# A change to a kernel

A Trainium2 kernel in raw Bass. Each change is traced through the code before it is run; then its result is given, and at the end why.

## The inputs

From the reference program:

~~~python
kernel_name = 'mk_hybrid_d1_jaxref_r8_b0eea7'
~~~

The reference program's inputs, by name, type and shape:

~~~text
L0_attn_a_x: float32 [4, 1024, 128]
L0_attn_a_Wv: float32 [128, 256]
L0_attn_a_bv: float32 [256]
L0_attn_a_Wg: float32 [128, 256]
L0_attn_a_bg: float32 [256]
L0_attn_a_Win: float32 [128, 128]
L0_attn_a_bin_: float32 [128]
L0_attn_a_Wout: float32 [256, 128]
L0_attn_a_bout: float32 [128]
L0_attn_a_g_qq: float32 [128]
L0_attn_a_b_qq: float32 [128]
L0_attn_a_g_qk: float32 [128]
L0_attn_a_b_qk: float32 [128]
L0_attn_a_g_lq: float32 [128]
L0_attn_a_b_lq: float32 [128]
L0_attn_a_g_lk: float32 [128]
L0_attn_a_b_lk: float32 [128]
L0_attn_b_q_w: float32 [16, 64, 128]
L0_attn_b_q_b: float32 [16, 1, 64]
L0_attn_b_k_w: float32 [16, 64, 128]
L0_attn_b_k_b: float32 [16, 1, 64]
L0_attn_b_v_w: float32 [16, 64, 128]
L0_attn_b_v_b: float32 [16, 1, 64]
L0_attn_b_l_w: float32 [128, 1024]
L0_attn_b_l_b: float32 [1, 128]
L0_ffn_Wr: float32 [128, 8]
L0_ffn_W1: float32 [8, 128, 512]
L0_ffn_b1: float32 [8, 512]
L0_ffn_W2: float32 [8, 512, 128]
L0_ffn_b2: float32 [8, 128]
~~~

## The kernel

This version passes the check below. Parts that the changes do not touch are left out, as marked.

~~~python
from contextlib import ExitStack
import concourse.bass as bass
from concourse import mybir
F32 = mybir.dt.float32
F32R = mybir.dt.float32r
BF16 = mybir.dt.bfloat16
U32 = mybir.dt.uint32
I32 = mybir.dt.int32
ALU = mybir.AluOpType
ACT = mybir.ActivationFunctionType
X_AXIS = mybir.AxisListType.X
P = 128
B = 4
S = 1024
T = S // P
HALF = 512
GROUP = 32
INNER = 256
EH = INNER // P
E = 8
CAP = int(S / E * 1.25)
HID = 512
HC = HID // P
SLOTS = E * CAP
ST = SLOTS // P
HEADS = 16
HD = 64
PAIRS = HEADS // 2
EPS = 1e-5
NEWTON = 3
SKIPPED = float(4 * B * SLOTS)
WQ, WK, LO, WV, BQ, BK, BV, WCOLS = 0, P, 2 * P, 4 * P, 5 * P, 5 * P + 1, 5 * P + 2, 6 * P + 2
def bass_hybrid(nc, x, wv, bv, wg, win, wout, bout, cols_a, wr, w1, b1, w2, b2, wqkv, bqk, bvv, wl, bl, out):
    with ExitStack() as keep:
        def sb(name, shape, dt=F32, stack=keep):
            return stack.enter_context(nc.sbuf_tensor(name, shape, dt))
        def sem(name):
            return keep.enter_context(nc.semaphore(name))
        bank = keep.enter_context(nc.psum_tensor("bank", [P, 8, HALF], F32))
        xres = sb("xres", [P, B * T, P])
        xhat = sb("xhat", [P, T, P])
        xhat_r = sb("xhat_r", [P, T, P])
        xT = sb("xT", [P, S])
        xT_hi = sb("xT_hi", [P, S], F32R)
        xT_lo = sb("xT_lo", [P, S], F32R)
# ... lines 46 to 59 left out
        before = sb("before", [P, P], BF16)
# ... lines 61 to 66 left out
        xslots = nc.dram_tensor("xslots", [B * SLOTS, P], F32, kind="Internal").ap()
        wpairs = nc.dram_tensor("wpairs", [PAIRS * P, WCOLS], F32, kind="Internal").ap()
        yslots = nc.dram_tensor("yslots", [B * SLOTS, P], F32, kind="Internal").ap()
# ... lines 70 to 83 left out
        ln_tr = sem("ln_tr")
        ln_xT = sem("ln_xT")
        ln_hi = sem("ln_hi")
# ... lines 87 to 89 left out
        a_xs, a_gs, a_v, a_lkt, a_usq = sem("a_xs"), sem("a_gs"), sem("a_v"), sem("a_lkt"), sem("a_usq")
        a_feat, a_vbias, a_u, a_at = sem("a_feat"), sem("a_vbias"), sem("a_u"), sem("a_at")
        a_state, a_gated, a_res = sem("a_state"), sem("a_gated"), sem("a_res")
        f_lg, f_pos, f_str, f_h, f_y, f_ytr = (sem(n) for n in ("f_lg", "f_pos", "f_str", "f_h", "f_y", "f_ytr"))
        f_sub, f_exp, f_m, f_idx = sem("f_sub"), sem("f_exp"), sem("f_m"), sem("f_idx")
        f_xs, f_ha, f_hd, f_ya, f_ys = (sem(n) for n in ("f_xs", "f_ha", "f_hd", "f_ya", "f_ys"))
# ... lines 96 to 99 left out
        c_proj, c_hi, c_pev = (sem(n) for n in ("c_proj", "c_hi", "c_pev"))
# ... lines 101 to 104 left out
        def hold(engine, s, value):
            engine.wait_ge(s, value)
            engine.sem_inc(waits, 1)
        class Steps:
            def __init__(self, engine, s):
                self.engine, self.sem, self.n = engine, s, 0
            def wait(self):
                self.engine.wait_ge(self.sem, self.n)
            def done(self, ins):
                self.n = self.n + 1
                ins.then_inc(self.sem, 1)
            def then(self, ins):
                self.done(ins)
                self.wait()
# ... lines 119 to 129 left out
        LN_ROUTE, LN_MAIN = 0, 5
        def norms_vector(v, step, norms, m=None):
            def row_tile(b, t):
                return xres[:, bass.ds(b * T + t, 1), :].rearrange("p a c -> p (a c)")
# ... lines 134 to 146 left out
            for _ in range(NEWTON):
                step.then(nc.vector.tensor_tensor(z, y, y, ALU.mult))
                step.then(nc.vector.tensor_tensor(z, z, half_var[:, 0:w], ALU.mult))
                step.then(nc.vector.scalar_tensor_tensor(out=y, in0=z, scalar=1.5, in1=y, op0=ALU.add, op1=ALU.mult))
            if m is not None:
                hold(v, f_ld, 16 * m)
            for i, (n, b, xh) in enumerate(norms):
                if not (isinstance(n, int) and n == 1):
                    v.wait_ge(ln_tr, (n - 1) * T)
                for t in range(T):
                    c = i * T + t
                    nc.vector.tensor_scalar(xh[:, t, :], row_tile(b, t), meanvar[:, c, 0:1], rstd[:, c:c + 1],
                                            ALU.subtract, ALU.mult).then_inc(ln_xhat, 1)
        def bias_vector(v, step, n, b, bias):
            xb = xres[:, bass.ds(b * T, T), :]
            v.wait_ge(ln_xhat, (n + 1) * T)
            step.done(nc.vector.tensor_tensor(xb, xb, bias[:].unsqueeze(1).to_broadcast([P, T, P]), ALU.add))
        def xT_scalar(a, n):
            for h in range(2):
                c = slice(h * HALF, (h + 1) * HALF)
                a.wait_ge(ln_tr, n * T + 4 * (h + 1))
                nc.scalar.activation(xT[:, c], bank[:, LN_MAIN + h, :], ACT.Copy).then_inc(ln_xT, 1)
                a.wait_ge(ln_xT, 2 * n + h + 1)
                nc.scalar.activation(xT_hi[:, c], xT[:, c], ACT.Copy).then_inc(ln_hi, 1)
        def xT_lo_vector(v, n):
            for h in range(2):
                c = slice(h * HALF, (h + 1) * HALF)
                v.wait_ge(ln_hi, n + h + 2)
                nc.vector.tensor_tensor(xT_lo[:, c], xT[:, c], xT_hi[:, c].bitcast(F32), ALU.subtract).then_inc(ln_lo, 1)
        def ln_tensor(pe, n, xh, bk):
            for t in range(T):
                pe.wait_ge(ln_xhat, n * T + t + 1)
                nc.tensor.transpose(bank[:, bk + t // 4, (t % 4) * P:(t % 4 + 1) * P], xh[:, t, :], ident[:]).then_inc(ln_tr, 1)
        def ln_scalar(a, n, dst, bk):
            for h in range(2):
                a.wait_ge(ln_tr, n * T + 4 * (h + 1))
                nc.scalar.activation(dst[:, h * HALF:(h + 1) * HALF], bank[:, bk + h, :], ACT.Copy).then_inc(ln_xT, 1)
        def cols(i, n=P):
            return slice(i * n, (i + 1) * n)
        stage_f = keep
        def small(name, dt=F32):
            return sb(name, [P, T, E], dt, stack=stage_f)
# ... lines 189 to 207 left out
        THIRD_A, THIRD_C = 4, 1
        TR = [(2, 0, 4), (3, 4, 8), (4, 8, ST)]
        def over_e(t):
            return t.unsqueeze(2).to_broadcast([P, T, E])
        def logits_tensor(pe, m, n):
            pe.wait_ge(ln_xT, 2 * n + 2)
            for t in range(T):
                ins = nc.tensor.matmul(bank[:, 0, t * E:(t + 1) * E], xT_r[:, cols(t)], wr_sb[:], start=True, stop=True)
            ins.then_inc(f_lg, 1)
        def positions(pe, m):
            pe.wait_ge(f_m, m + 1)
            pos = bank[:, 1, 0:T * E].rearrange("p (t e) -> p t e", e=E)
            nc.tensor.matmul(bank[:, 1, 0:T * E], before[:], chosen[:].rearrange("p t e -> p (t e)"), start=True, stop=False)
            for t in range(T - 1):
                ins = nc.tensor.matmul(pos[:, t + 1:T, :], ones[:], chosen[:, t:t + 1, :].to_broadcast([P, T - 1 - t, E]),
                                       start=False, stop=(t == T - 2))
            ins.then_inc(f_pos, 1)
        def slots_tensor(pe, m, third):
            pe.wait_ge(f_ld, 16 * (m + 1))
            for bk, lo, hi in TR[:2] + [(third, *TR[2][1:])]:
                for i in range(lo, hi):
                    nc.tensor.transpose(bank[:, bk, cols(i - lo)], slots_sb[:, i, :], ident[:]).then_inc(f_str, 1)
        def experts_tensor(pe, m, beside, residual=None):
            def up(e):
                if e >= 2:
                    pe.wait_ge(f_ha, E * m + e - 1)
                for c in range(HC):
                    ins = nc.tensor.matmul(bank[:, 2 + 2 * (e % 2) + c // 2, cols(c % 2, CAP)], w1_sb[:, e, cols(c)],
                                           xsT[:, cols(e, CAP)], start=True, stop=True)
                    if c % 2:
                        ins.then_inc(f_h, 1)
            def down(e):
                if e == 0 and residual:
                    pe.wait_ge(*residual)
                pe.wait_ge(f_ha, E * m + e + 1)
                if e >= 2:
                    pe.wait_ge(f_ya, E * m + e - 1)
                for c in range(HC):
                    ins = nc.tensor.matmul(bank[:, 6 + e % 2, 0:CAP], w2_sb[:, e, c, :], hT[:, e % 2, c, :],
                                           start=(c == 0), stop=(c == HC - 1))
                ins.then_inc(f_y, 1)
            pe.wait_ge(f_xs, 3 * m + 2)
            up(0)
            for e in range(1, E):
                if e == 1:
                    pe.wait_ge(f_xs, 3 * (m + 1))
                up(e)
                down(e - 1)
                beside(e)
            down(E - 1)
            pe.wait_ge(f_ya, E * (m + 1))
            for bk, lo, hi in TR:
                for i in range(lo, hi):
                    nc.tensor.transpose(bank[:, bk, cols(i - lo)], yT[:, cols(i)], ident[:]).then_inc(f_ytr, 1)
        def behind_tensor(pe, m, n, residual, with_experts=True):
            def beside(e):
                if e == 3:
                    ln_tensor(pe, n, xhat_r, LN_ROUTE)
                if e == 4:
                    logits_tensor(pe, m, n)
                if e == 7:
                    positions(pe, m)
            if with_experts:
                experts_tensor(pe, m - 1, beside, residual)
            else:
                pe.wait_ge(*residual)
                for e in (3, 4, 7):
                    beside(e)
            ln_tensor(pe, n + 1, xhat, LN_MAIN)
        def last_behind_tensor(pe, m, n, residual):
            def beside(e):
                if e == 1:
                    positions(pe, m)
            pe.wait_ge(f_xs, 3 * m)
            ln_tensor(pe, n, xhat_r, LN_ROUTE)
            logits_tensor(pe, m, n)
            experts_tensor(pe, m - 1, beside, residual)
        def probs_scalar(a, m):
            a.wait_ge(f_sub, m + 1)
            nc.scalar.activation(ex[:], lg[:], ACT.Exp).then_inc(f_exp, 1)
        def behind_scalar(a, m, n, third, with_experts=True):
            def beside(e):
                if e == 3:
                    ln_scalar(a, n, xT_r, LN_ROUTE)
                if e == 5:
                    probs_scalar(a, m)
            if with_experts:
                slots_scalar(a, m - 1, third)
                experts_scalar(a, m - 1, beside)
            else:
                for e in (3, 5):
                    beside(e)
            xT_scalar(a, n + 1)
        def last_behind_scalar(a, m, n):
            slots_scalar(a, m - 1, THIRD_C)
            ln_scalar(a, n, xT_r, LN_ROUTE)
            probs_scalar(a, m)
            experts_scalar(a, m - 1, lambda e: None)
        def slots_scalar(a, m, third):
            for bk, lo, hi in TR[:2] + [(third, *TR[2][1:])]:
                a.wait_ge(f_str, ST * m + hi)
                nc.scalar.activation(xsT[:, lo * P:hi * P], bank[:, bk, 0:(hi - lo) * P], ACT.Copy).then_inc(f_xs, 1)
        def experts_scalar(a, m, beside):
            def hidden(e):
                if e >= 2:
                    a.wait_ge(f_y, E * m + e - 1)
                for c in range(HC):
                    if c % 2 == 0:
                        a.wait_ge(f_h, 2 * E * m + 2 * e + c // 2 + 1)
                    ins = nc.scalar.activation(hT[:, e % 2, c, :], bank[:, 2 + 2 * (e % 2) + c // 2, cols(c % 2, CAP)],
                                               ACT.Relu, bias=b1_sb[:, e * HC + c:e * HC + c + 1])
                ins.then_inc(f_ha, 1)
            def answer(e):
                a.wait_ge(f_y, E * m + e + 1)
                nc.scalar.activation(yT[:, cols(e, CAP)], bank[:, 6 + e % 2, 0:CAP], ACT.Identity,
                                     bias=b2_sb[:, e:e + 1]).then_inc(f_ya, 1)
            hidden(0)
            for e in range(1, E):
                hidden(e)
                answer(e - 1)
                beside(e)
            answer(E - 1)
            for bk, lo, hi in TR:
                a.wait_ge(f_ytr, ST * m + hi)
                nc.scalar.activation(slots_sb[:, lo:hi, :], bank[:, bk, 0:(hi - lo) * P].rearrange("p (t c) -> p t c", c=P),
                                     ACT.Copy).then_inc(f_ys, 1)
        def route_vector(v, step, m, b):
            v.wait_ge(f_lg, m + 1)
            logits = bank[:, 0, 0:T * E].rearrange("p (t e) -> p t e", e=E)
            step.then(nc.vector.tensor_reduce(nmax[:], logits, X_AXIS, ALU.max))
            nc.vector.tensor_tensor(lg[:], logits, over_e(nmax[:]), ALU.subtract).then_inc(f_sub, 1)
            v.wait_ge(f_exp, m + 1)
            step.then(nc.vector.tensor_reduce(rsum[:], ex[:], X_AXIS, ALU.add))
            step.then(nc.vector.reciprocal(rinv[:], rsum[:]))
            step.then(nc.vector.tensor_tensor(pr[:], ex[:], over_e(rinv[:]), ALU.mult))
# ... lines 343 to 370 left out
        ROUTE_STEPS = 4 + 5 + 1 + 5 + 3 + 4 + 3
        def norm_steps(rows):
            return rows * T + 5 + 3 * NEWTON
        def combine_tiles(v, step, m, b, k, tiles):
            if k == 0 and tiles[0] == 0:
                step.then(nc.vector.tensor_copy(wtok[:].rearrange("p k t -> p (k t)"),
                                                wtok_ring[:, bass.ds(b, 1), :].rearrange("p a c -> p (a c)")))
            if tiles[0] == 0:
                hold(v, f_ga[k], 16 * T * m)
            if k == 1 and tiles[0] == 0:
                hold(v, f_comb, 2 * T * m + T)
            for t in tiles:
                xr = xres[:, bass.ds(b * T + t, 1), :].rearrange("p a c -> p (a c)")
                nc.vector.scalar_tensor_tensor(out=xr, in0=yg[:, k, t, :], scalar=wtok[:, k, t:t + 1], in1=xr,
                                               op0=ALU.mult, op1=ALU.add).then_inc(f_comb, 1)
        def combine_vector(v, step, m, b):
            for k in range(2):
                combine_tiles(v, step, m, b, k, range(T))
            hold(v, f_comb, 2 * T * (m + 1))
        def scatter(p, m):
            hold(p, f_idx, m + 1)
            for k in range(2):
                for t in range(T):
                    nc.gpsimd.indirect_dma_start(out=xslots[:, :], out_offset=bass.IndirectOffsetOnAxis(ap=row_s[:, k, t:t + 1], axis=0),
                                                 in_=xhat_r[:, t, :], in_offset=None,
                                                 bounds_check=B * SLOTS - 1, oob_is_err=False).then_inc(f_sc, 16)
        def gather(p, step, m, b):
            hold(p, f_comb, 2 * T * m)
            step.then(nc.gpsimd.tensor_copy(row_g[:].rearrange("p k t -> p (k t)"),
                                            row_ring[:, bass.ds(b, 1), :].rearrange("p a c -> p (a c)")))
            hold(p, f_st, 16 * (m + 1))
            for k in range(2):
                for t in range(T):
                    nc.gpsimd.indirect_dma_start(out=yg[:, k, t, :], out_offset=None, in_=yslots[:, :],
                                                 in_offset=bass.IndirectOffsetOnAxis(ap=row_g[:, k, t:t + 1], axis=0),
                                                 bounds_check=B * SLOTS - 1, oob_is_err=False).then_inc(f_ga[k], 16)
        def load_slots(sp, m, b):
            hold(sp, f_st, 16 * m)
            hold(sp, f_sc, 256 * m)
            sp.dma_start(slots_sb[:], xslots[bass.ds(b * SLOTS, SLOTS), :].rearrange("(i p) c -> p i c", p=P)).then_inc(f_ld, 16)
        def store_slots(sp, m, b):
            hold(sp, f_ys, 3 * (m + 1))
            sp.dma_start(yslots[bass.ds(b * SLOTS, SLOTS), :].rearrange("(i p) c -> p i c", p=P), slots_sb[:]).then_inc(f_st, 16)
        stage_a = ExitStack()
        wa_sb = sb("wa_sb", [P, P + 2 * INNER], stack=stage_a)
        wa_hi, wa_lo = (sb(n, [P, P + 2 * INNER], F32R, stack=stage_a) for n in ("wa_hi", "wa_lo"))
        WG, WVA = P, P + INNER
        w_raw = [sb(f"w_raw{i}", [P, LO], stack=stage_a) for i in range(2)]
        w_parts = [sb(f"w_parts{i}", [P, WCOLS], F32R, stack=stage_a) for i in range(2)]
        wout_sb = sb("wout_sb", [P, EH, P], stack=stage_a)
        bv_sb = sb("bv_sb", [P, INNER], stack=stage_a)
        ca = sb("ca", [P, 11], stack=stage_a)
        m_quad = sb("m_quad", [P, P], stack=stage_a)
        m_lin = sb("m_lin", [P, P], stack=stage_a)
        base = sb("base", [P, S], stack=stage_a)
        qqT, qkT, lqT, lkT = (sb(n, [P, S], stack=stage_a) for n in ("qqT", "qkT", "lqT", "lkT"))
        gateT = sb("gateT", [P, EH, S], stack=stage_a)
        vact = sb("vact", [P, T, INNER], stack=stage_a)
        lk = sb("lk", [P, T, P], stack=stage_a)
        relu_m = sb("relu_m", [P, S], stack=stage_a)
        attnT = sb("attnT", [P, S], stack=stage_a)
        state = sb("state", [P, T, INNER], stack=stage_a)
        KV_BANK = [2, 2, 3, 3, 4, 4, 5]
        def a_tensor(pe, r, n, with_experts=True):
            if not (isinstance(r, int) and r <= 2):
                pe.wait_ge(f_ys, 3 * (r - 1))
            for h in range(2):
                pe.wait_ge(ln_hi, n + h + 2)
                x_hi, x_lo, o = xT_hi[:, cols(h, HALF)], xT_lo[:, cols(h, HALF)], bank[:, 2 + h, :]
                nc.tensor.matmul(o, wa_hi[:, 0:P], x_hi, start=True, stop=False)
                nc.tensor.matmul(o, wa_lo[:, 0:P], x_hi, start=False, stop=False)
                pe.wait_ge(ln_lo, n + h + 2)
                nc.tensor.matmul(o, wa_hi[:, 0:P], x_lo, start=False, stop=True).then_inc(a_xproj, 1)
            for e in range(EH):
                c = slice(WG + e * P, WG + (e + 1) * P)
                for h in range(2):
                    x_hi, x_lo, o = xT_hi[:, cols(h, HALF)], xT_lo[:, cols(h, HALF)], bank[:, 4 + 2 * e + h, :]
                    nc.tensor.matmul(o, wa_hi[:, c], x_hi, start=True, stop=False)
                    nc.tensor.matmul(o, wa_lo[:, c], x_hi, start=False, stop=False)
                    nc.tensor.matmul(o, wa_hi[:, c], x_lo, start=False, stop=True).then_inc(a_gproj, 1)
            pe.wait_ge(f_idx, r)
            for t in range(T):
                if t == 4:
                    pe.wait_ge(a_xs, 2 * r + 2)
                x_hi, x_lo, o = xT_hi[:, cols(t)], xT_lo[:, cols(t)], bank[:, t // 2, cols(t % 2, INNER)]
                nc.tensor.matmul(o, x_hi, wa_hi[:, WVA:], start=True, stop=False)
                nc.tensor.matmul(o, x_hi, wa_lo[:, WVA:], start=False, stop=False)
                nc.tensor.matmul(o, x_lo, wa_hi[:, WVA:], start=False, stop=True).then_inc(a_vproj, 1)
            pe.wait_ge(a_gs, 4 * r + 2)
            pe.wait_ge(a_feat, 4 * r + 1)
            for t in range(T):
                nc.tensor.transpose(bank[:, 4 + t // 4, cols(t % 4)], lkT[:, cols(t)], ident[:]).then_inc(a_lktr, 1)
            pe.wait_ge(a_gs, 4 * r + 4)
            pe.wait_ge(a_feat, 4 * r + 3)
            for t in range(T):
                nc.tensor.matmul(bank[:, 6 + t // 4, cols(t % 4)], qkT[:, cols(t)], qqT[:, cols(t)],
                                 start=True, stop=True).then_inc(a_sq, 1)
            pe.wait_ge(a_feat, 4 * r + 4)
            pe.wait_ge(a_vbias, 4 * r + 2)
            for t in range(T):
                nc.tensor.matmul(bank[:, t // 4, cols(t % 4)], lkT[:, cols(t)], lqT[:, cols(t)],
                                 start=True, stop=True).then_inc(a_sl, 1)
            pe.wait_ge(a_v, 4 * r + 4)
            pe.wait_ge(a_lkt, 2 * r + 2)
            for t in range(T - 1):
                nc.tensor.matmul(bank[:, KV_BANK[t], cols(t % 2, INNER)], lk[:, t, :], vact[:, t, :],
                                 start=True, stop=True).then_inc(a_kv, 1)
            pe.wait_ge(a_at, 2 * r + 2)
            for e in range(EH):
                for t in range(T):
                    o = bank[:, (6 if e == 0 else 0) + t // 4, cols(t % 4)]
                    ins = nc.tensor.matmul(o, vact[:, t, cols(e)], attnT[:, cols(t)], start=True, stop=(t == 0))
                    if t > 0:
                        if e == 0:
                            pe.wait_ge(a_state, 7 * r + t)
                        ins = nc.tensor.matmul(o, state[:, t, cols(e)], lqT[:, cols(t)], start=False, stop=True)
                    ins.then_inc(a_o, 1)
            if with_experts:
                pe.wait_ge(a_state, 7 * (r + 1))
                slots_tensor(pe, r - 1, THIRD_A)
            pe.wait_ge(a_gated, 4 * r + 4)
            for t in range(T):
                for e in range(EH):
                    ins = nc.tensor.matmul(bank[:, 6 + t // 4, cols(t % 4)], gateT[:, e, cols(t)], wout_sb[:, e, :],
                                           start=(e == 0), stop=(e == EH - 1))
                ins.then_inc(a_out, 1)
        def a_scalar(a, r):
            for h in range(2):
                a.wait_ge(a_xproj, 2 * r + h + 1)
                nc.scalar.activation(base[:, cols(h, HALF)], bank[:, 2 + h, :], ACT.Silu, bias=ca[:, 2:3]).then_inc(a_xs, 1)
            for e in range(EH):
                for h in range(2):
                    a.wait_ge(a_gproj, 4 * r + 2 * e + h + 1)
                    nc.scalar.activation(gateT[:, e, cols(h, HALF)], bank[:, 4 + 2 * e + h, :], ACT.Silu,
                                         bias=ca[:, e:e + 1]).then_inc(a_gs, 1)
            for k in range(4):
                a.wait_ge(a_vbias, 4 * r + k + 1)
                nc.scalar.activation(vact[:, 2 * k:2 * k + 2, :], vact[:, 2 * k:2 * k + 2, :], ACT.Silu).then_inc(a_v, 1)
            for h in range(2):
                a.wait_ge(a_lktr, T * r + 4 * (h + 1))
                nc.scalar.activation(lk[:, 4 * h:4 * h + 4, :], bank[:, 4 + h, :].rearrange("p (t c) -> p t c", c=P),
                                     ACT.Copy).then_inc(a_lkt, 1)
            for h in range(2):
                a.wait_ge(a_u, 2 * r + h + 1)
                nc.scalar.activation(relu_m[:, cols(h, HALF)], relu_m[:, cols(h, HALF)], ACT.Square).then_inc(a_usq, 1)
        def split_vector(v, step, b):
            for i in range(2):
                v.wait_ge(load_w[i], 64 * (b + 1))
                raw, hi, lo = w_raw[i][:, 0:LO], w_parts[i][:, 0:LO], w_parts[i][:, LO:2 * LO]
                bq = w_parts[i][:, BQ:BQ + 1].bitcast(F32)
                step.done(nc.vector.tensor_scalar(w_raw[i][:, WQ:WQ + P], w_raw[i][:, WQ:WQ + P], HD ** -0.5, None, ALU.mult))
                step.then(nc.vector.tensor_scalar(bq, bq, HD ** -0.5, None, ALU.mult))
                step.then(nc.vector.tensor_copy(hi, raw))
                nc.vector.tensor_tensor(lo, raw, hi.bitcast(F32), ALU.subtract).then_inc(w_split, 1)
        def split_loads(sp, b):
            for i in range(2):
                biases, pair = w_parts[i][:, BQ:].bitcast(F32), 2 * b + i
                sp.dma_start(w_raw[i][:], wqkv[:, pair, 0:LO]).then_inc(load_w[i], 16)
                sp.dma_start(w_parts[i][:, WV:WV + P].bitcast(F32), wqkv[:, pair, LO:]).then_inc(load_w[i], 16)
                sp.dma_start(biases[:, 0:2], bqk[:, pair, :]).then_inc(load_w[i], 16)
                sp.dma_start(biases[:, 2:], bvv[pair, :].partition_broadcast(P)).then_inc(load_w[i], 16)
        def split_stores(sp, b):
            for i in range(2):
                pair = 2 * b + i
                sp.wait_ge(w_split, pair + 1)
                sp.dma_start(wpairs[pair * P:(pair + 1) * P, :], w_parts[i][:].bitcast(F32)).then_inc(w_stored, 16)
        def a_vector(v, step, r, n, b):
            xT_lo_vector(v, n)
            bias_vector(v, step, n, b, bout_sb)
            split_vector(v, step, b)
            v.wait_ge(a_xs, 2 * r + 2)
            for dst, c in ((lkT, 9), (qkT, 5), (qqT, 3), (lqT, 7)):
                nc.vector.tensor_scalar(dst[:], base[:], ca[:, c:c + 1], ca[:, c + 1:c + 2], ALU.mult, ALU.add).then_inc(a_feat, 1)
            for k in range(4):
                v.wait_ge(a_vproj, T * r + 2 * (k + 1))
                nc.vector.tensor_tensor(vact[:, 2 * k:2 * k + 2, :], bank[:, k, :].rearrange("p (t c) -> p t c", c=INNER),
                                        bv_sb[:].unsqueeze(1).to_broadcast([P, 2, INNER]), ALU.add).then_inc(a_vbias, 1)
            for h in range(2):
                v.wait_ge(a_sq, T * r + 4 * (h + 1))
                nc.vector.scalar_tensor_tensor(
                    out=relu_m[:, cols(h, HALF)].rearrange("p (t c) -> p t c", c=P),
                    in0=bank[:, 6 + h, :].rearrange("p (t c) -> p t c", c=P), scalar=0.0,
                    in1=m_quad[:].unsqueeze(1).to_broadcast([P, 4, P]), op0=ALU.max, op1=ALU.mult).then_inc(a_u, 1)
            for h in range(2):
                v.wait_ge(a_sl, T * r + 4 * (h + 1))
                step.done(nc.vector.tensor_tensor(
                    attnT[:, cols(h, HALF)].rearrange("p (t c) -> p t c", c=P),
                    bank[:, h, :].rearrange("p (t c) -> p t c", c=P),
                    m_lin[:].unsqueeze(1).to_broadcast([P, 4, P]), ALU.mult))
            step.wait()
            for h in range(2):
                v.wait_ge(a_usq, 2 * r + h + 1)
                nc.vector.tensor_tensor(attnT[:, cols(h, HALF)], relu_m[:, cols(h, HALF)], attnT[:, cols(h, HALF)],
                                        ALU.add).then_inc(a_at, 1)
            for t in range(1, T):
                v.wait_ge(a_kv, 7 * r + min(t + t % 2, T - 1))
                kv = bank[:, KV_BANK[t - 1], cols((t - 1) % 2, INNER)]
                if t == 1:
                    nc.vector.tensor_copy(state[:, t, :], kv).then_inc(a_state, 1)
                else:
                    v.wait_ge(a_state, 7 * r + t - 1)
                    nc.vector.tensor_tensor(state[:, t, :], kv, state[:, t - 1, :], ALU.add).then_inc(a_state, 1)
            for e in range(EH):
                for h in range(2):
                    v.wait_ge(a_o, 2 * T * r + T * e + 4 * (h + 1))
                    nc.vector.tensor_tensor(gateT[:, e, cols(h, HALF)], bank[:, (6 if e == 0 else 0) + h, :],
                                            gateT[:, e, cols(h, HALF)], ALU.mult).then_inc(a_gated, 1)
            for h in range(2):
                v.wait_ge(a_out, T * r + 4 * (h + 1))
                xr = xres[:, bass.ds(b * T + 4 * h, 4), :]
                nc.vector.tensor_tensor(xr, bank[:, 6 + h, :].rearrange("p (t c) -> p t c", c=P), xr, ALU.add).then_inc(a_res, 1)
            hold(v, a_res, 2 * r + 2)
        stage_a.close()
        stage_c = ExitStack()
        ws = [sb(f"ws{i}", [P, WCOLS], F32R, stack=stage_c) for i in range(2)]
        qst = [[sb(f"q{i}{h}", [P, 2, S], F32R, stack=stage_c) for h in range(2)] for i in range(2)]
        kst = [[sb(f"k{i}{h}", [P, S], F32R, stack=stage_c) for h in range(2)] for i in range(2)]
        vst = [sb(f"v{i}", [P, T, P], stack=stage_c) for i in range(2)]
        prob = [[sb(f"prob{i}{h}", [P, S], stack=stage_c) for h in range(2)] for i in range(2)]
        vsc = [sb(f"vsc{i}", [P, P], stack=stage_c) for i in range(2)]
        nmx = sb("nmx", [P, 4], stack=stage_c)
        zsum = sb("zsum", [P, 4], stack=stage_c)
        zinv = sb("zinv", [P, 4], stack=stage_c)
        ctxT = sb("ctxT", [P, S], stack=stage_c)
        SC = [(0, 1), (2, 3)]
        CX = (4, 5)
        PJ = (6, 7)
        FIRST_PJ = (7, 2, 3, 4, 6, 5)
        SPAN = 2 * T
        def rows(h):
            return slice(h * HD, (h + 1) * HD)
        def project(pe, par, pi, k, bk, n=None):
            w = ws[par]
            if k == 0:
                pe.wait_ge(c_stage[par], 8 * (pi - par + 2))
            if n is not None and k == 1:
                pe.wait_ge(ln_hi, n + 3)
            if k < 4:
                c, x_hi, x_lo = WQ if k < 2 else WK, xT_hi[:, cols(k % 2, HALF)], xT_lo[:, cols(k % 2, HALF)]
                nc.tensor.matmul(bank[:, bk, :], w[:, c:c + P], x_hi, start=True, stop=False)
                nc.tensor.matmul(bank[:, bk, :], w[:, LO + c:LO + c + P], x_hi, start=False, stop=False)
                if n is not None and k < 2:
                    pe.wait_ge(ln_lo, n + k + 2)
                ins = nc.tensor.matmul(bank[:, bk, :], w[:, c:c + P], x_lo, start=False, stop=True)
            else:
                for t in range(4):
                    ins = nc.tensor.matmul(bank[:, bk, cols(t)], xT[:, cols(4 * (k - 4) + t)], w[:, WV:WV + P].bitcast(F32),
                                           start=True, stop=True)
            ins.then_inc(c_proj, 1)
        def out_tensor(pe, pi, pair_row, n, last):
            if n == 0:
                pe.wait_ge(c_ctx, 2 * (pi + 1))
            if last:
                pe.wait_ge(c_res, 2 * pi - 1 + n)
            else:
                pe.wait_ge(c_pev, 6 * (pi + 3) - 1 + n)
            for t in range(4):
                ins = nc.tensor.matmul(bank[:, PJ[n], cols(t)], ctxT[:, cols(4 * n + t)],
                                       wl_sb[:, bass.ds(pair_row, 1), :].rearrange("p a c -> p (a c)"), start=True, stop=True)
            ins.then_inc(c_out, 1)
        def out_vector(v, pi, b, n):
            v.wait_ge(c_out, 2 * pi + n + 1)
            if n == 0:
                v.wait_ge(c_res, 2 * pi)
            xr = xres[:, bass.ds(b * T + 4 * n, 4), :]
            nc.vector.tensor_tensor(xr, bank[:, PJ[n], :].rearrange("p (t c) -> p t c", c=P), xr, ALU.add).then_inc(c_res, 1)
        def proj_hi(a, par, pr_i, k, bk):
            w = ws[par]
            a.wait_ge(c_proj, 6 * pr_i + k + 1)
            for h in range(2):
                r = rows(h)
                dst = qst[par][h][r, 0, cols(k % 2, HALF)] if k < 2 else kst[par][h][r, cols(k % 2, HALF)]
                bias = (w[r, BQ:BQ + 1] if k < 2 else w[r, BK:BK + 1]).bitcast(F32)
                nc.scalar.activation(dst, bank[r, bk, :], ACT.Identity, bias=bias).then_inc(c_hi, 1)
        def proj_lo(v, par, pr_i, k, bk):
            w = ws[par]
            if k >= 4:
                v.wait_ge(c_proj, 6 * pr_i + k + 1)
                nc.vector.tensor_tensor(vst[par][:, 4 * (k - 4):4 * (k - 3), :],
                                        bank[:, bk, :].rearrange("p (t c) -> p t c", c=P),
                                        w[:, BV:BV + P].bitcast(F32).unsqueeze(1).to_broadcast([P, 4, P]), ALU.add).then_inc(c_pev, 1)
                return
            for h in range(2):
                r, o = rows(h), rows(1 - h)
                v.wait_ge(c_hi, 8 * pr_i + 2 * k + h + 1)
                if k < 2:
                    hi, lo = qst[par][h][r, 0, cols(k, HALF)], qst[par][h][r, 1, cols(k, HALF)]
                    bias = w[r, BQ:BQ + 1].bitcast(F32)
                else:
                    hi, lo = kst[par][h][r, cols(k - 2, HALF)], kst[par][h][o, cols(k - 2, HALF)]
                    bias = w[r, BK:BK + 1].bitcast(F32)
                ins = nc.vector.scalar_tensor_tensor(out=lo, in0=bank[r, bk, :], scalar=bias, in1=hi.bitcast(F32),
                                                     op0=ALU.add, op1=ALU.subtract)
            ins.then_inc(c_pev, 1)
        def q_copy(sp, par, pr_i):
            for part in range(2):
                if part == 0:
                    hold(sp, c_hi, 8 * pr_i + 4)
                else:
                    hold(sp, c_pev, 6 * pr_i + 2)
                for h in range(2):
                    src = qst[par][h][rows(h), part, :].bitcast(F32)
                    dst = qst[par][h][rows(1 - h), part, :].bitcast(F32)
                    sp.dma_start(dst, src).then_inc(c_dup[h], 16)
        def scores(pe, par, j, g, pi, first=False):
            for h in range(2):
                if j == 0:
                    pe.wait_ge(c_dup[h], 32 * (pi + 1))
                if not first:
                    pe.wait_ge(c_exp, 2 * g + h - 1)
                for n in range(2):
                    o = bank[:, SC[h][n], :]
                    kk = kst[par][h][:, cols(j)]
                    nc.tensor.matmul(o, kk, qst[par][h][:, 0, cols(n, HALF)], start=True, stop=False)
                    ins = nc.tensor.matmul(o, kk, qst[par][h][:, 1, cols(n, HALF)], start=False, stop=True)
                ins.then_inc(c_qk, 1)
        def context(pe, j, g, pr_i):
            s = j % 2
            if j == 0:
                pe.wait_ge(c_ctx, 2 * pr_i)
            pe.wait_ge(c_vs, g + 1)
            for n in range(2):
                for h in range(2):
                    ins = nc.tensor.matmul(bank[rows(h), CX[n], :], vsc[s][:, rows(h)], prob[s][h][:, cols(n, HALF)],
                                           start=(j == 0), stop=(j == T - 1))
            ins.then_inc(c_av, 1)
        def score_max(v, g, s):
            for h in range(2):
                v.wait_ge(c_qk, 2 * g + h + 1)
                nc.vector.tensor_reduce(nmx[:, 2 * s + h:2 * s + h + 1], bank[:, SC[h][0]:SC[h][0] + 2, :],
                                        mybir.AxisListType.XY, ALU.max, negate=True).then_inc(c_max, 1)
        def score_exp(a, g, s):
            for h in range(2):
                a.wait_ge(c_max, 2 * g + h + 1)
                nc.scalar.activation(prob[s][h][:].rearrange("p (n c) -> p n c", c=HALF), bank[:, SC[h][0]:SC[h][0] + 2, :],
                                     ACT.Exp, bias=nmx[:, 2 * s + h:2 * s + h + 1],
                                     accum_out=zsum[:, 2 * s + h:2 * s + h + 1]).then_inc(c_exp, 1)
        def scale_v(v, step, par, j, g):
            s = j % 2
            v.wait_ge(c_exp, 2 * g + 2)
            step.then(nc.vector.reciprocal(zinv[:, 2 * s:2 * s + 2], zsum[:, 2 * s:2 * s + 2]))
            nc.vector.tensor_tensor(vsc[s][:].rearrange("p (h c) -> p h c", c=HD),
                                    vst[par][:, j, :].rearrange("p (h c) -> p h c", c=HD),
                                    zinv[:, 2 * s:2 * s + 2].unsqueeze(2).to_broadcast([P, 2, HD]), ALU.mult).then_inc(c_vs, 1)
        def steps_of(g0, pair0):
            for s in range(SPAN):
                yield s, s // T, s % T, g0 + s, pair0 + s // T
        def c_body_tensor(pe, g0, pair0, pair_row, first, last):
            for s, par, j, g, pi in steps_of(g0, pair0):
                if not (last and s == SPAN - 1):
                    if j == T - 1:
                        pe.wait_ge(c_pev, 6 * (pi + 1) + 4)
                        scores(pe, 1 - par, 0, g + 1, pi + 1)
                    else:
                        scores(pe, par, j + 1, g + 1, pi)
                if j < 6 and not (last and par == 1):
                    if j < 2:
                        pe.wait_ge(c_res, 2 * (pi - 2) + j + 1)
                    else:
                        pe.wait_ge(c_pev, 6 * (pi + 1) + j - 1)
                    project(pe, 1 - par, pi + 1, j, PJ[j % 2])
                if j >= 6 and not (first and par == 0):
                    out_tensor(pe, pi - 1, pair_row + par - 1, j - 6, last and par == 1)
                context(pe, j, g, pi)
        def ctx_evac(a, pi):
            a.wait_ge(c_av, T * (pi + 1))
            a.wait_ge(c_out, 2 * pi)
            for n in range(2):
                nc.scalar.activation(ctxT[:, cols(n, HALF)], bank[:, CX[n], :], ACT.Copy).then_inc(c_ctx, 1)
        def c_body_scalar(a, g0, pair0, first, last):
            for s, par, j, g, pi in steps_of(g0, pair0):
                if j == 0 and not (first and par == 0):
                    ctx_evac(a, pi - 1)
                if 1 <= j < 5 and not (last and par == 1):
                    proj_hi(a, 1 - par, pi + 1, j - 1, PJ[(j - 1) % 2])
                if not (last and s == SPAN - 1):
                    if j == 0 or (last and par == 1):
                        a.wait_ge(c_av, g)
                    score_exp(a, g + 1, (j + 1) % 2)
        def c_body_vector(v, step, g0, pair0, b, first, last, m=None, b_comb=None):
            for s, par, j, g, pi in steps_of(g0, pair0):
                if not (last and s == SPAN - 1):
                    score_max(v, g + 1, (j + 1) % 2)
                if j == 0 and not first:
                    out_vector(v, pi - 2, b, 1)
                if 1 <= j < 7 and not (last and par == 1):
                    proj_lo(v, 1 - par, pi + 1, j - 1, PJ[(j - 1) % 2])
                if j == T - 1 and not (first and par == 0):
                    out_vector(v, pi - 1, b, 0)
                if not (last and s == SPAN - 1):
                    v.wait_ge(c_av, g)
                    scale_v(v, step, (par + (j + 1) // T) % 2, (j + 1) % T, g + 1)
                if last and par == 1:
                    combine_tiles(v, step, m, b_comb, j // 4, [2 * (j % 4), 2 * (j % 4) + 1])
        MIDDLE = PAIRS // 2 - 2
        def c_tensor(pe, r, n):
            pe.wait_ge(ln_hi, n + 2)
            pe.wait_ge(f_ys, 3 * (r + B - 1))
            g0, p0 = PAIRS * T * r, PAIRS * r
            for k in range(6):
                project(pe, 0, p0, k, FIRST_PJ[k], n)
            pe.wait_ge(c_pev, 6 * p0 + 4)
            scores(pe, 0, 0, g0, p0, first=True)
            pe.wait_ge(c_pev, 6 * p0 + 6)
            c_body_tensor(pe, g0, p0, 0, True, False)
            with pe.Fori(1, 1 + MIDDLE) as it:
                c_body_tensor(pe, g0 + SPAN * it, p0 + 2 * it, 2 * it, False, False)
            it = 1 + MIDDLE
            c_body_tensor(pe, g0 + SPAN * it, p0 + 2 * it, 2 * it, False, True)
            slots_tensor(pe, r + B - 1, THIRD_C)
            for h in range(2):
                out_tensor(pe, p0 + PAIRS - 1, PAIRS - 1, h, True)
        def c_scalar(a, r):
            g0, p0 = PAIRS * T * r, PAIRS * r
            for k in range(4):
                proj_hi(a, 0, p0, k, FIRST_PJ[k])
            score_exp(a, g0, 0)
            c_body_scalar(a, g0, p0, True, False)
            with a.Fori(1, 1 + MIDDLE) as it:
                c_body_scalar(a, g0 + SPAN * it, p0 + 2 * it, False, False)
            it = 1 + MIDDLE
            c_body_scalar(a, g0 + SPAN * it, p0 + 2 * it, False, True)
            ctx_evac(a, p0 + PAIRS - 1)
        def c_vector(v, step, r, n, b, b_comb):
            g0, p0 = PAIRS * T * r, PAIRS * r
            xT_lo_vector(v, n)
            for k in range(6):
                proj_lo(v, 0, p0, k, FIRST_PJ[k])
            score_max(v, g0, 0)
            bias_vector(v, step, n, b, bl_sb)
            scale_v(v, step, 0, 0, g0)
            begin = step.n
            c_body_vector(v, step, g0, p0, b, True, False)
            with v.Fori(1, 1 + MIDDLE) as it:
                step.n = begin + SPAN * it
                c_body_vector(v, step, g0 + SPAN * it, p0 + 2 * it, b, False, False)
            it = 1 + MIDDLE
            step.n = begin + SPAN * it
            c_body_vector(v, step, g0 + SPAN * it, p0 + 2 * it, b, False, True, r + B - 2, b_comb)
            out_vector(v, p0 + PAIRS - 2, b, 1)
            for h in range(2):
                out_vector(v, p0 + PAIRS - 1, b, h)
            hold(v, c_res, 2 * (p0 + PAIRS))
        def stage_pair(sp, pi, pair_row, par):
            hold(sp, c_pev, 6 * (pi - 1))
            sp.dma_start(ws[par][:].bitcast(F32), wpairs[bass.ds(pair_row * P, P), :]).then_inc(c_stage[par], 16)
        def c_sync(sp, r, pair_loads, last):
            p0 = PAIRS * r
            q_copy(sp, 0, p0)
            q_copy(sp, 1, p0 + 1)
            pair_loads()
            with sp.Fori(1, PAIRS // 2) as it:
                for par in range(2):
                    stage_pair(sp, p0 + 2 * it + par, 2 * it + par, par)
                    q_copy(sp, par, p0 + 2 * it + par)
            if not last:
                for par in range(2):
                    stage_pair(sp, p0 + PAIRS + par, par, par)
        stage_c.close()
        block = keep.enter_context(nc.Block())
        ITER_A = [0, 1]
        @block.sync
        def _(sp):
            xv = x.rearrange("(t p) c -> p t c", p=P)
            sp.dma_start(xres[:, 0:T, :], xv[:, 0:T, :]).then_inc(load_x0, 16)
            for dst, src in ((wa_sb[:, 0:P], win), (wa_sb[:, WG:WVA], wg), (wa_sb[:, WVA:], wv), (ca[:], cols_a)):
                sp.dma_start(dst, src).then_inc(load_a, 16)
            sp.dma_start(bout_sb[:], bout.partition_broadcast(P)).then_inc(load_a, 16)
# ... lines 839 to 878 left out
        def _(p):
# ... lines 880 to 886 left out
            step.done(nc.gpsimd.memset(m_lin[:], 0.0))
            step.done(nc.gpsimd.iota(rev[:], [[-1, E]], base=E, channel_multiplier=0, allow_small_or_imprecise_dtypes=True))
            step.done(nc.gpsimd.iota(rowbase[:], [[SLOTS, B], [CAP, E]], base=0, channel_multiplier=0,
                                     allow_small_or_imprecise_dtypes=True))
            step.wait()
            step.then(nc.gpsimd.affine_select(out=ident[:], in_=ident[:], compare_op=ALU.is_equal, fill=0.0, base=0,
                                              pattern=[[-1, P]], channel_multiplier=1))
            step.then(nc.gpsimd.affine_select(out=before[:], in_=before[:], compare_op=ALU.is_gt, fill=0.0, base=0,
                                              pattern=[[1, P]], channel_multiplier=-1))
            for g in range(P // GROUP):
# ... lines 897 to 1000 left out
ZEROED = 2 * 16 * (B * ST // T)
def kernel(**inputs):
# ... lines 1003 to 1005 left out
    def get(name):
        return np.asarray(inputs["L0_" + name])
    def attn(name):
        return get("attn_a_" + name)
# ... lines 1010 to 1022 left out
    args = {n: nc.dram_tensor("in_" + n, a.shape, mybir.dt.from_np(a.dtype), kind="ExternalInput").ap() for n, a in arrays.items()}
    result = nc.dram_tensor("out_x", (B * S, P), F32, kind="ExternalOutput").ap()
# ... lines 1025 to 1028 left out
~~~

## The check

Each version is built for the chip and then run in the instruction-level simulator with its race detector on. The run must end, and the outputs must be finite and agree with the reference within bounds. A version can fail by a data race, a semaphore race, a deadlock, NaN or inf, wrong values, a read of memory that it has not written, or a refusal by the build. The simulator fills memory that was never written with NaN and refuses most reads of bytes that still belong to an earlier tile.

## Change 1, to the kernel above

~~~diff
--- before.py
+++ after.py
@@ -255,6 +255,7 @@
                 down(e - 1)
                 beside(e)
             down(E - 1)
+            beside(E)
             pe.wait_ge(f_ya, E * (m + 1))
             for bk, lo, hi in TR:
                 for i in range(lo, hi):
@@ -267,13 +268,15 @@
                     logits_tensor(pe, m, n)
                 if e == 7:
                     positions(pe, m)
+                if e == E:
+                    pe.wait_ge(f_ya, E * m - 1)
+                    ln_tensor(pe, n + 1, xhat, LN_MAIN)
             if with_experts:
                 experts_tensor(pe, m - 1, beside, residual)
             else:
                 pe.wait_ge(*residual)
-                for e in (3, 4, 7):
+                for e in (3, 4, 7, E):
                     beside(e)
-            ln_tensor(pe, n + 1, xhat, LN_MAIN)
         def last_behind_tensor(pe, m, n, residual):
             def beside(e):
                 if e == 1:
@@ -291,13 +294,14 @@
                     ln_scalar(a, n, xT_r, LN_ROUTE)
                 if e == 5:
                     probs_scalar(a, m)
+                if e == E:
+                    xT_scalar(a, n + 1)
             if with_experts:
                 slots_scalar(a, m - 1, third)
                 experts_scalar(a, m - 1, beside)
             else:
-                for e in (3, 5):
+                for e in (3, 5, E):
                     beside(e)
-            xT_scalar(a, n + 1)
         def last_behind_scalar(a, m, n):
             slots_scalar(a, m - 1, THIRD_C)
             ln_scalar(a, n, xT_r, LN_ROUTE)
@@ -327,6 +331,7 @@
                 answer(e - 1)
                 beside(e)
             answer(E - 1)
+            beside(E)
             for bk, lo, hi in TR:
                 a.wait_ge(f_ytr, ST * m + hi)
                 nc.scalar.activation(slots_sb[:, lo:hi, :], bank[:, bk, 0:(hi - lo) * P].rearrange("p (t c) -> p t c", c=P),
@@ -430,21 +435,22 @@
         relu_m = sb("relu_m", [P, S], stack=stage_a)
         attnT = sb("attnT", [P, S], stack=stage_a)
         state = sb("state", [P, T, INNER], stack=stage_a)
-        KV_BANK = [2, 2, 3, 3, 4, 4, 5]
+        V_BANK = [0, 1, 6, 7]
+        KV_BANK = [6, 6, 7, 7, 4, 4, 5]
         def a_tensor(pe, r, n, with_experts=True):
-            if not (isinstance(r, int) and r <= 2):
-                pe.wait_ge(f_ys, 3 * (r - 1))
             for h in range(2):
                 pe.wait_ge(ln_hi, n + h + 2)
-                x_hi, x_lo, o = xT_hi[:, cols(h, HALF)], xT_lo[:, cols(h, HALF)], bank[:, 2 + h, :]
+                x_hi, x_lo, o = xT_hi[:, cols(h, HALF)], xT_lo[:, cols(h, HALF)], bank[:, 7 - h, :]
                 nc.tensor.matmul(o, wa_hi[:, 0:P], x_hi, start=True, stop=False)
                 nc.tensor.matmul(o, wa_lo[:, 0:P], x_hi, start=False, stop=False)
                 pe.wait_ge(ln_lo, n + h + 2)
                 nc.tensor.matmul(o, wa_hi[:, 0:P], x_lo, start=False, stop=True).then_inc(a_xproj, 1)
+            if not (isinstance(r, int) and r <= 2):
+                pe.wait_ge(f_ys, 3 * (r - 1))
             for e in range(EH):
                 c = slice(WG + e * P, WG + (e + 1) * P)
                 for h in range(2):
-                    x_hi, x_lo, o = xT_hi[:, cols(h, HALF)], xT_lo[:, cols(h, HALF)], bank[:, 4 + 2 * e + h, :]
+                    x_hi, x_lo, o = xT_hi[:, cols(h, HALF)], xT_lo[:, cols(h, HALF)], bank[:, 4 - 2 * e + h, :]
                     nc.tensor.matmul(o, wa_hi[:, c], x_hi, start=True, stop=False)
                     nc.tensor.matmul(o, wa_lo[:, c], x_hi, start=False, stop=False)
                     nc.tensor.matmul(o, wa_hi[:, c], x_lo, start=False, stop=True).then_inc(a_gproj, 1)
@@ -452,7 +458,7 @@
             for t in range(T):
                 if t == 4:
                     pe.wait_ge(a_xs, 2 * r + 2)
-                x_hi, x_lo, o = xT_hi[:, cols(t)], xT_lo[:, cols(t)], bank[:, t // 2, cols(t % 2, INNER)]
+                x_hi, x_lo, o = xT_hi[:, cols(t)], xT_lo[:, cols(t)], bank[:, V_BANK[t // 2], cols(t % 2, INNER)]
                 nc.tensor.matmul(o, x_hi, wa_hi[:, WVA:], start=True, stop=False)
                 nc.tensor.matmul(o, x_hi, wa_lo[:, WVA:], start=False, stop=False)
                 nc.tensor.matmul(o, x_lo, wa_hi[:, WVA:], start=False, stop=True).then_inc(a_vproj, 1)
@@ -463,7 +469,7 @@
             pe.wait_ge(a_gs, 4 * r + 4)
             pe.wait_ge(a_feat, 4 * r + 3)
             for t in range(T):
-                nc.tensor.matmul(bank[:, 6 + t // 4, cols(t % 4)], qkT[:, cols(t)], qqT[:, cols(t)],
+                nc.tensor.matmul(bank[:, 2 + t // 4, cols(t % 4)], qkT[:, cols(t)], qqT[:, cols(t)],
                                  start=True, stop=True).then_inc(a_sq, 1)
             pe.wait_ge(a_feat, 4 * r + 4)
             pe.wait_ge(a_vbias, 4 * r + 2)
@@ -478,7 +484,7 @@
             pe.wait_ge(a_at, 2 * r + 2)
             for e in range(EH):
                 for t in range(T):
-                    o = bank[:, (6 if e == 0 else 0) + t // 4, cols(t % 4)]
+                    o = bank[:, (2 if e == 0 else 0) + t // 4, cols(t % 4)]
                     ins = nc.tensor.matmul(o, vact[:, t, cols(e)], attnT[:, cols(t)], start=True, stop=(t == 0))
                     if t > 0:
                         if e == 0:
@@ -487,6 +493,7 @@
                     ins.then_inc(a_o, 1)
             if with_experts:
                 pe.wait_ge(a_state, 7 * (r + 1))
+                pe.wait_ge(a_gated, 4 * r + 2)
                 slots_tensor(pe, r - 1, THIRD_A)
             pe.wait_ge(a_gated, 4 * r + 4)
             for t in range(T):
@@ -497,11 +504,11 @@
         def a_scalar(a, r):
             for h in range(2):
                 a.wait_ge(a_xproj, 2 * r + h + 1)
-                nc.scalar.activation(base[:, cols(h, HALF)], bank[:, 2 + h, :], ACT.Silu, bias=ca[:, 2:3]).then_inc(a_xs, 1)
+                nc.scalar.activation(base[:, cols(h, HALF)], bank[:, 7 - h, :], ACT.Silu, bias=ca[:, 2:3]).then_inc(a_xs, 1)
             for e in range(EH):
                 for h in range(2):
                     a.wait_ge(a_gproj, 4 * r + 2 * e + h + 1)
-                    nc.scalar.activation(gateT[:, e, cols(h, HALF)], bank[:, 4 + 2 * e + h, :], ACT.Silu,
+                    nc.scalar.activation(gateT[:, e, cols(h, HALF)], bank[:, 4 - 2 * e + h, :], ACT.Silu,
                                          bias=ca[:, e:e + 1]).then_inc(a_gs, 1)
             for k in range(4):
                 a.wait_ge(a_vbias, 4 * r + k + 1)
@@ -543,13 +550,13 @@
                 nc.vector.tensor_scalar(dst[:], base[:], ca[:, c:c + 1], ca[:, c + 1:c + 2], ALU.mult, ALU.add).then_inc(a_feat, 1)
             for k in range(4):
                 v.wait_ge(a_vproj, T * r + 2 * (k + 1))
-                nc.vector.tensor_tensor(vact[:, 2 * k:2 * k + 2, :], bank[:, k, :].rearrange("p (t c) -> p t c", c=INNER),
+                nc.vector.tensor_tensor(vact[:, 2 * k:2 * k + 2, :], bank[:, V_BANK[k], :].rearrange("p (t c) -> p t c", c=INNER),
                                         bv_sb[:].unsqueeze(1).to_broadcast([P, 2, INNER]), ALU.add).then_inc(a_vbias, 1)
             for h in range(2):
                 v.wait_ge(a_sq, T * r + 4 * (h + 1))
                 nc.vector.scalar_tensor_tensor(
                     out=relu_m[:, cols(h, HALF)].rearrange("p (t c) -> p t c", c=P),
-                    in0=bank[:, 6 + h, :].rearrange("p (t c) -> p t c", c=P), scalar=0.0,
+                    in0=bank[:, 2 + h, :].rearrange("p (t c) -> p t c", c=P), scalar=0.0,
                     in1=m_quad[:].unsqueeze(1).to_broadcast([P, 4, P]), op0=ALU.max, op1=ALU.mult).then_inc(a_u, 1)
             for h in range(2):
                 v.wait_ge(a_sl, T * r + 4 * (h + 1))
@@ -573,7 +580,7 @@
             for e in range(EH):
                 for h in range(2):
                     v.wait_ge(a_o, 2 * T * r + T * e + 4 * (h + 1))
-                    nc.vector.tensor_tensor(gateT[:, e, cols(h, HALF)], bank[:, (6 if e == 0 else 0) + h, :],
+                    nc.vector.tensor_tensor(gateT[:, e, cols(h, HALF)], bank[:, (2 if e == 0 else 0) + h, :],
                                             gateT[:, e, cols(h, HALF)], ALU.mult).then_inc(a_gated, 1)
             for h in range(2):
                 v.wait_ge(a_out, T * r + 4 * (h + 1))
@@ -595,7 +602,7 @@
         SC = [(0, 1), (2, 3)]
         CX = (4, 5)
         PJ = (6, 7)
-        FIRST_PJ = (7, 2, 3, 4, 6, 5)
+        FIRST_PJ = (7, 6, 5, 2, 4, 5)
         SPAN = 2 * T
         def rows(h):
             return slice(h * HD, (h + 1) * HD)
@@ -765,9 +772,12 @@
         MIDDLE = PAIRS // 2 - 2
         def c_tensor(pe, r, n):
             pe.wait_ge(ln_hi, n + 2)
-            pe.wait_ge(f_ys, 3 * (r + B - 1))
             g0, p0 = PAIRS * T * r, PAIRS * r
             for k in range(6):
+                if k == 3:
+                    pe.wait_ge(f_ys, 3 * (r + B - 1))
+                if k == 5:
+                    pe.wait_ge(c_pev, 6 * p0 + 3)
                 project(pe, 0, p0, k, FIRST_PJ[k], n)
             pe.wait_ge(c_pev, 6 * p0 + 4)
             scores(pe, 0, 0, g0, p0, first=True)
~~~

### Trace

1. The diff, in order.
 - `experts_tensor`: adds `beside(E)` after `down(E - 1)`.
 - `behind_tensor`: moves `ln_tensor(n + 1, xhat, LN_MAIN)` (banks 5, 6) into `beside(E)` behind `f_ya >= E*m - 1`.
 - `behind_scalar`, `experts_scalar`: `xT_scalar(n + 1)` moves before the `slots_sb` evacuation (banks 2, 3, 4; `f_ys`).
 - `a_tensor`, `a_scalar`, `a_vector`: xproj banks 2,3 become 7,6; the `f_ys` wait moves below xproj; gproj e=1 moves 6,7 to 2,3; vproj 0..3 to 0,1,6,7; sq 6,7 to 2,3; kv `[6,6,7,7,4,4,5]`; a_o e=0 6,7 to 2,3; an `a_gated` wait precedes the slots.
 - `FIRST_PJ` becomes (7,6,5,2,4,5); `c_tensor` takes `f_ys` at k=3 and `c_pev` at k=5.

2. Is the `f_ya` threshold right? `behind_tensor` runs experts m-1, whose answer(e) brings `f_ya` to 8(m-1)+e+1. 8m-1 is answer(6), the last reader of bank 6. For m=1 that is 7, for m=4 it is 31. Bank 5 was last written by up(7) (banks 4,5) and read by hidden(7); `down(7)` already waited `f_ha, E*m+e+1`. Answer(7) is still reading bank 7, which LN_MAIN does not touch. The banks are free.

3. With no experts, m is presumably 1 and the wait is `f_ya >= 7`. Is it met? The call itself is left out. Whether 7 is already met then depends on left-out lines.

4. Can the earlier LN deadlock? TensorE at `beside(E)` needs answer(6) and `ln_xhat`. ScalarE issues answer(6), answer(7), then `xT_scalar`, which needs `ln_tr` from those transposes. After them TensorE waits `f_ya >= 8m`, already supplied by answer(7), and transposes yT; ScalarE evacuates after that. No cycle. In `norms_vector`, the printed `(n - 1) * T` wait for index n+1 asks for transposes older than route n, and `f_ld >= 16*m` is the load experts m-1 already consumed. Part of that body and the VectorE call sequence are left out; the `norms` list takes several norms in one call, and no printed line makes xhat depend on `f_ys` of these experts.

5. Other callers: loops pass e=1..7, so `e == E` fires once. `last_behind_tensor` tests only `e == 1`, and the scalar version passes `lambda e: None`, so the added calls do nothing there. yT transposes to banks 2,3,4 still follow the full `f_ya` wait.

6. xproj without `f_ys`: bank 7 at h=0. With experts, `f_ya >= E*(m+1)` was already waited on TensorE, so answer(7) has read it. Without them, `pe.wait_ge(*residual)` precedes; its argument comes from a left-out call, but it gates reuse of the residual banks 6,7. Bank 6 at h=1 was LN_MAIN's second half: the `ln_hi n+3` wait follows ScalarE's own `a.wait_ge(ln_xT, ...)` on the copy that read bank 6. Both are closed.

7. gproj then writes 4,5 and 2,3. Evacuation reads 2,3,4, and now issues after `xT_scalar`, so `ln_hi` no longer implies it; only `f_ys, 3 * (r - 1)` does. For r=3 the value is 6, experts 1 complete. Bank 5 is LN_MAIN's first half, covered by `ln_hi n+2`.

8. The guard skips integer r <= 2. For r=0 and 1 the threshold is at most 0. For an integer r=2 it would skip a 3, and banks 2,3,4 could collide only if experts had evacuated them before. `ITER_A = [0, 1]` suggests only two rows are peeled as integers with later r a register, for which the guard does not skip. The calls are left out, so this stays a residual risk rather than a finding.

9. vproj: `f_idx >= r` covers banks 0,1 (routing); t=4 first enters bank 6, and `a_xs >= 2r+2` is waited exactly there, covering both xproj reads of 7 and 6. VectorE uses `V_BANK[k]`, matching t//2. lktr on 4,5 has `a_gs >= 4r+2`, the two e=0 reads. sq on 2,3 has `a_gs >= 4r+4`, the e=1 reads. The scalar index `4 - 2*e + h` matches the writer.

10. sl on 0,1 has `a_vbias >= 4r+2`, which are k=0,1 in banks 0,1. kv in 6,7 has `a_v >= 4r+4`; each a_v activation waited `a_vbias`, so k=2,3 have read 6,7. kv in 4,5 has `a_lkt >= 2r+2`. VectorE at t=1 and 2 waits for 2 kv results, t=3 and 4 for 4, t=7 for 7, so no shared bank is read while its other half is being written.

11. a_o e=0 into 2,3: sq was read under `a_u`; ScalarE squared after `a_u`; VectorE issued `a_at` after `a_usq`; TensorE waits `a_at >= 2r+2`. Closed. e=1 uses 0,1, whose sl reads finished at `step.wait()` before `a_at`.

12. Slots transpose to 2,3,4. Would they overwrite attention output? `a_gated >= 4r+2` is both e=0 reads of 2,3, and `a_state >= 7(r+1)` frees bank 4. VectorE needs only `a_o` increments already issued, so no hang. a_out into 6,7 follows `a_state` 7r+7 (kv read) and `a_gated >= 4r+4`.

13. `c_tensor`: k=0 bank 7 and k=1 bank 6 (with `ln_hi n+3`) close as in step 6; k=2 bank 5 closes by `ln_hi n+2`. k=3 bank 2 and k=4 bank 4 follow `f_ys`. k=5 reuses bank 5 after `c_pev >= 6p0+3`; proj_lo for k=2 gives the third increment, and it waited both `c_hi` reads of that bank. ScalarE and VectorE can reach k=2 with k=3 and k=4 issued, so no cycle. First scores use 0..3 after `c_pev >= 6p0+4`, freeing bank 2; context in 4,5 follows `c_pev >= 6p0+6`, as does the first reuse of 6,7.

14. Does the earlier xT overwrite meet old readers? The transposes behind `ln_tr` follow earlier projection matmuls on TensorE; the Trainium skill states matmuls complete in program order, and VectorE's xT_lo read was waited through `ln_lo`. Closed.

15. Every moved bank has a matching wait. The riskiest access is gproj into 2,3,4 beside the delayed evacuation, closed by the moved `f_ys` wait for register r; the guard in step 8 and the unprinted VectorE order are the remaining doubts. A pass is expected.

Verdict before the run: it passes the check (chance of passing: 82 in 100).

### Result

The version passed the check.

## Why change 1 passed

A near version failed with a data race:

~~~text
PsumBankConflict: PSUM bank conflict (core 0): PE WRITE(bank) and the earlier Activation READ(bank) both use PSUM bank 6, partitions 0-31, and nothing orders them: the earlier instruction is Activation instruction #3 and engine PE is only synchronized with Activation instructions through #2.
Prior Instruction I-1006 : ACT Activation wait:S[ln_tr]>=16 out=[dt.float32@xT_set+512:[[1024, 128], [1, 512]]] in=[dt.float32@bank_set+3072:[[4096, 128], [1, 512]], 0, 1, 0] func=ActivationFunctionType.Copy  update:S[ln_xT]++1
[cut]
~~~

From that version to this one:

~~~diff
--- before.py
+++ after.py
@@ -441,5 +441,5 @@
             for h in range(2):
                 pe.wait_ge(ln_hi, n + h + 2)
-                x_hi, x_lo, o = xT_hi[:, cols(h, HALF)], xT_lo[:, cols(h, HALF)], bank[:, 6 + h, :]
+                x_hi, x_lo, o = xT_hi[:, cols(h, HALF)], xT_lo[:, cols(h, HALF)], bank[:, 7 - h, :]
                 nc.tensor.matmul(o, wa_hi[:, 0:P], x_hi, start=True, stop=False)
                 nc.tensor.matmul(o, wa_lo[:, 0:P], x_hi, start=False, stop=False)
@@ -505,5 +505,5 @@
             for h in range(2):
                 a.wait_ge(a_xproj, 2 * r + h + 1)
-                nc.scalar.activation(base[:, cols(h, HALF)], bank[:, 6 + h, :], ACT.Silu, bias=ca[:, 2:3]).then_inc(a_xs, 1)
+                nc.scalar.activation(base[:, cols(h, HALF)], bank[:, 7 - h, :], ACT.Silu, bias=ca[:, 2:3]).then_inc(a_xs, 1)
             for e in range(EH):
                 for h in range(2):
~~~

The near version broke at the first projection of `a_tensor`, which now writes bank 6, the second of the two banks that `xT_scalar` drains. LN_MAIN is 5, so the second half of xT sits in bank 6. At h=0 TensorE waits only for `ln_hi` n+2, which covers the first half's copy out of bank 5 and its `xT_hi` write.

The near version wrote `bank[:, 6 + h, :]`, so bank 6 came first. Its message shows this: the Activation read I-1006 waits `ln_tr` >= 16, which fits n=1, h=1 (8 + 8), writes `xT_set+512` and reads bank 6, while PE is synchronized only through Activation #2. The read is #3.

The passing line is `bank[:, 7 - h, :]`: bank 7 at h=0, bank 6 at h=1, after `pe.wait_ge(ln_hi, n + h + 2)` reaches n+3. ScalarE gives that increment only after `a.wait_ge(ln_xT, 2 * n + h + 1)` for the bank 6 copy. The reader `bank[:, 7 - h, :]` in `a_scalar` was changed to match.

The rule comes from the message and the Trainium skill's PSUM page: two engines' accesses to one bank and quadrant must be ordered.

On a chip. No chip run of this version is shown, and a pass in the simulator leaves that open.

The trace in hindsight. The forecast was right. Step 6 decided it: bank 7 first, and bank 6 only behind `ln_hi` n+3, which follows the ScalarE copy. The thresholds recount: 8m-1 gives 7 and 31, `c_pev` 6p0+3 is the k=2 evacuation, and the `KV_BANK` waits are 2, 2, 4, 4, 6, 6, 7.

Step 15 named the `gproj` write to banks 2, 3 and 4 as riskiest; the near run shows the bank 6 order was at least as tight.

Step 3 (the threshold without experts), step 4 (VectorE order), step 6 (what `residual` holds) and step 8 (an integer r of 2) leaned on left-out calls. The pass settles these for the simulator run only.

To carry over. When a matmul is moved into PSUM banks that another engine drains half by half, match each half's wait to the bank that half overwrites, and check that the reader's bank index moved with the writer's.
